# Last group's statistics and group G-2's accumulation moved to the end of the GNN block, with the FFN prologue reordered on ScalarE and TensorE

A Trainium2 kernel in raw Bass, reviewed for correctness before it was run.

## The reference

~~~python
import numpy as np
import jax
import jax.numpy as jnp
def _softmax(x, axis=-1):
    return jax.nn.softmax(x, axis=axis)
def _gelu(x):
    return jax.nn.gelu(x, approximate=True)
def _silu(x):
    return jax.nn.silu(x)
def _sigmoid(x):
    return jax.nn.sigmoid(x)
def _layernorm(x, axis=-1, eps=1e-5):
    m = jnp.mean(x, axis=axis, keepdims=True)
    v = jnp.var(x, axis=axis, keepdims=True)
    return (x - m) / jnp.sqrt(v + eps)
def _scatter_add(tgt, idx, src, axis=0):
    return tgt.at[idx].add(src)
def _segment_sum(src, seg, n):
    return jax.ops.segment_sum(src, seg, n)
kernel_name = 'mk_adj_ffn_d1_adj_256_57b0e8'
def setup_inputs(seed: int = 0):
    np.random.seed(seed)
    _w = jnp.asarray
    def _rec_inputs():
        import jax
        import jax.numpy as jnp
        _gk = jax.random.key(seed)
        x = -0.0002928 + 1 * jax.random.normal(jax.random.fold_in(_gk, 1), (128, 128, 256), jnp.float32)
        _a = jax.random.bernoulli(jax.random.fold_in(_gk, 2), 0.03125, (128, 128, 128))
        _a = jnp.logical_or(_a, jnp.swapaxes(_a, -1, -2))
        _a = jnp.logical_or(_a, jnp.eye(128, dtype=bool))
        _af = _a.astype(jnp.float32)
        _af = _af * jax.random.uniform(jax.random.fold_in(_gk, 3), (128, 128, 128), jnp.float32, 0.05, 1)
        adj = _af
        return x, adj
    x, adj = _rec_inputs()
    def _L0_gnn_setup():
        import jax, jax.numpy as jnp
        import numpy as np
        B, N, DIN, DOUT = (8, 2048, 256, 256)
        ALPHA = 0.2
        EPS = 1e-06
        key = jax.random.key(seed)
        k1, k2, k3, k4 = jax.random.split(key, 4)
        h = jax.random.normal(k1, (B, N, DIN), dtype=jnp.float32)
        adj = jax.random.uniform(k2, (B, N, N), dtype=jnp.float32)
        gain = 1.414
        limW = gain * np.sqrt(6.0 / (DIN + DOUT))
        W = jax.random.uniform(k3, (DIN, DOUT), minval=-limW, maxval=limW, dtype=jnp.float32)
        lima = gain * np.sqrt(6.0 / (2 * DOUT + 1))
        a = jax.random.uniform(k4, (2 * DOUT, 1), minval=-lima, maxval=lima, dtype=jnp.float32)
        return {'h': h, 'adj': adj, 'W': W, 'a': a}
    _L0_gnn_all = _L0_gnn_setup()
    _L0_gnn_in = {k: v for k, v in _L0_gnn_all.items() if k in ('W', 'a', )}
    del _L0_gnn_all
    def _L0_ffn_setup():
        import jax, jax.numpy as jnp
        import numpy as np
        BN_EPS = 0.001
        def _bn(h, g, b, m, v):
            return g * (h - m) * jax.lax.rsqrt(v + BN_EPS) + b
        key = jax.random.key(seed)
        ks = jax.random.split(key, 8)
        B, F, Df = (256, 64, 256)
        E, H, D = (8, 256, 256)
        s1 = 1.0 / np.sqrt(Df)
        s2 = 1.0 / np.sqrt(H)
        return {'x': jax.random.normal(ks[0], (B, F, Df), jnp.float32), 'Wr': jax.random.normal(ks[1], (Df, E), jnp.float32) * s1, 'br': jnp.zeros((E,), jnp.float32), 'W1': jax.random.normal(ks[2], (E, Df, H), jnp.float32) * s1, 'b1': jnp.zeros((E, H), jnp.float32), 'g1': jnp.ones((E, H), jnp.float32), 'be1': jnp.zeros((E, H), jnp.float32), 'm1': jnp.zeros((E, H), jnp.float32), 'v1': jnp.ones((E, H), jnp.float32), 'W2': jax.random.normal(ks[3], (E, H, H), jnp.float32) * s2, 'b2': jnp.zeros((E, H), jnp.float32), 'g2': jnp.ones((E, H), jnp.float32), 'be2': jnp.zeros((E, H), jnp.float32), 'm2': jnp.zeros((E, H), jnp.float32), 'v2': jnp.ones((E, H), jnp.float32), 'Wo': jax.random.normal(ks[4], (E, H, D), jnp.float32) * s2, 'bo': jnp.zeros((E, D), jnp.float32)}
    _L0_ffn_all = _L0_ffn_setup()
    _L0_ffn_in = {k: v for k, v in _L0_ffn_all.items() if k in ('Wr', 'br', 'W1', 'b1', 'g1', 'be1', 'm1', 'v1', 'W2', 'b2', 'g2', 'be2', 'm2', 'v2', 'Wo', 'bo', )}
    del _L0_ffn_all
    return {
        "x": x,
        "adj": adj,
        "L0_gnn_W": _L0_gnn_in["W"],
        "L0_gnn_a": _L0_gnn_in["a"],
        "L0_ffn_Wr": _L0_ffn_in["Wr"],
        "L0_ffn_br": _L0_ffn_in["br"],
        "L0_ffn_W1": _L0_ffn_in["W1"],
        "L0_ffn_b1": _L0_ffn_in["b1"],
        "L0_ffn_g1": _L0_ffn_in["g1"],
        "L0_ffn_be1": _L0_ffn_in["be1"],
        "L0_ffn_m1": _L0_ffn_in["m1"],
        "L0_ffn_v1": _L0_ffn_in["v1"],
        "L0_ffn_W2": _L0_ffn_in["W2"],
        "L0_ffn_b2": _L0_ffn_in["b2"],
        "L0_ffn_g2": _L0_ffn_in["g2"],
        "L0_ffn_be2": _L0_ffn_in["be2"],
        "L0_ffn_m2": _L0_ffn_in["m2"],
        "L0_ffn_v2": _L0_ffn_in["v2"],
        "L0_ffn_Wo": _L0_ffn_in["Wo"],
        "L0_ffn_bo": _L0_ffn_in["bo"],
    }
def reference(x, adj, L0_gnn_W, L0_gnn_a, L0_ffn_Wr, L0_ffn_br, L0_ffn_W1, L0_ffn_b1, L0_ffn_g1, L0_ffn_be1, L0_ffn_m1, L0_ffn_v1, L0_ffn_W2, L0_ffn_b2, L0_ffn_g2, L0_ffn_be2, L0_ffn_m2, L0_ffn_v2, L0_ffn_Wo, L0_ffn_bo):
    import jax
    import jax.numpy as jnp
    def _L0_gnn_ref(h, adj, W, a):
        import jax, jax.numpy as jnp
        import numpy as np
        B, N, DIN, DOUT = (8, 2048, 256, 256)
        ALPHA = 0.2
        EPS = 1e-06
        Wh = jnp.einsum('bnd,df->bnf', h, W)
        a1 = a[:DOUT, 0]
        a2 = a[DOUT:, 0]
        s1 = Wh @ a1
        s2 = Wh @ a2
        e = s1[:, :, None] + s2[:, None, :]
        e = jnp.where(e > 0, e, ALPHA * e)
        e = e + jnp.log(adj + EPS)
        alpha_w = jax.nn.softmax(e, axis=-1)
        h_prime = jnp.einsum('bij,bjf->bif', alpha_w, Wh)
        return h_prime
    def _L0_ffn_ref(x, Wr, br, W1, b1, g1, be1, m1, v1, W2, b2, g2, be2, m2, v2, Wo, bo):
        import jax, jax.numpy as jnp
        import numpy as np
        BN_EPS = 0.001
        def _bn(h, g, b, m, v):
            return g * (h - m) * jax.lax.rsqrt(v + BN_EPS) + b
        feat = jnp.mean(x, axis=0)
        w = jax.nn.softmax(feat @ Wr + br, axis=-1)
        h = jnp.einsum('bfd,edh->bfeh', x, W1) + b1
        h = jax.nn.relu(_bn(h, g1, be1, m1, v1))
        h = jnp.einsum('bfeh,ehk->bfek', h, W2) + b2
        h = jax.nn.relu(_bn(h, g2, be2, m2, v2))
        y = jnp.einsum('bfeh,ehd->bfed', h, Wo) + bo
        return jnp.einsum('bfed,fe->bfd', y, w)
    x = x + _L0_gnn_ref(_layernorm(x, axis=-1), adj, L0_gnn_W, L0_gnn_a)
    x = x + _L0_ffn_ref(_layernorm(x, axis=-1), L0_ffn_Wr, L0_ffn_br, L0_ffn_W1, L0_ffn_b1, L0_ffn_g1, L0_ffn_be1, L0_ffn_m1, L0_ffn_v1, L0_ffn_W2, L0_ffn_b2, L0_ffn_g2, L0_ffn_be2, L0_ffn_m2, L0_ffn_v2, L0_ffn_Wo, L0_ffn_bo)
    return x
_drawn_inputs = setup_inputs
def setup_inputs(seed=0):
    import zlib
    import numpy as np
    out = dict(_drawn_inputs(seed))
    spreads = {'L0_ffn_br': (0.0, 0.328),
     'L0_ffn_b1': (0.0, 0.558),
     'L0_ffn_g1': (1.0, 0.541),
     'L0_ffn_be1': (0.0, 0.576),
     'L0_ffn_m1': (0.0, 0.55),
     'L0_ffn_v1': (1.0, 0.6),
     'L0_ffn_b2': (0.0, 0.403),
     'L0_ffn_g2': (1.0, 0.2),
     'L0_ffn_be2': (0.0, 0.406),
     'L0_ffn_m2': (0.0, 0.408),
     'L0_ffn_v2': (1.0, 0.6),
     'L0_ffn_bo': (0.0, 0.298)}
    factors = {'L0_ffn_Wr': 2.917}
    for name, (base, spread) in spreads.items():
        noise = np.random.default_rng([zlib.crc32(name.encode()), seed]).standard_normal(out[name].shape)
        drawn = base * np.exp(spread * noise) if base else spread * noise
        out[name] = jnp.asarray(drawn.astype(out[name].dtype))
    for name, factor in factors.items():
        out[name] = (out[name] * factor).astype(out[name].dtype)
    return out
~~~

## The kernel before

This version passed the check below.

Parts that the change does not touch are left out, as marked.

~~~python
from contextlib import ExitStack
import concourse.bass as bass
from concourse import mybir
F32 = mybir.dt.float32
F32R = mybir.dt.float32r
ALU = mybir.AluOpType
ACT = mybir.ActivationFunctionType
AX_X = mybir.AxisListType.X
P = 128
LN_EPS = 1e-5
ADJ_EPS = 1e-6
BN_EPS = 1e-3
SLOPE = 0.2
def wait(eng, sem, value):
    if isinstance(value, int) and value <= 0:
        return
    eng.wait_ge(sem, value)
def adj_ffn(nc, x, adj, gnn_w, gnn_a, wr, br, w1, b1, g1, be1, m1, v1, w2, b2, g2, be2, m2, v2, wo, bo, out):
    B, N, D = x.shape
    E = wr.shape[1]
    C = D // P
    GB = 4
    T = GB * N
    G = B // GB
    HB = GB // 2
    EC = E * C
    NW = 3 * E
# ... lines 28 to 30 left out
    out_g = out.rearrange("(g b) n d -> g n b d", b=GB)
    x1_dram = nc.dram_tensor("x1_scratch", (G, P, GB * D), F32, kind="Internal").ap()
    with ExitStack() as ctx:
        def sb(name, shape, dt=F32, stack=ctx):
            return stack.enter_context(nc.sbuf_tensor(name, shape, dt))
        def sem(name, stack=ctx):
            return stack.enter_context(nc.semaphore(name))
        ident = sb("ident", [P, P])
        minus_half = sb("minus_half", [P, 2 * EC])
        eps_cols = sb("eps_cols", [P, GB])
        minus_one = sb("minus_one", [P, GB])
        w_hi = sb("w_hi", [P, NW, C, D], F32R)
        w_lo = sb("w_lo", [P, NW, C, D], F32R)
        bn_cols = sb("bn_cols", [P, 4, EC])
        acc = sb("acc", [P, GB, D])
        mean_rstd = sb("mean_rstd", [P, G, GB])
        wr_sb = sb("wr_sb", [P, C, E])
        br_sb = sb("br_sb", [P, E])
        bo_sb = sb("bo_sb", [E, D])
        x1 = [sb(f"x1_{i}", [P, GB, D]) for i in range(2)]
        rstd2 = [sb(f"rstd2_{i}", [P, GB]) for i in range(2)]
        x1t = sb("x1t", [P, GB, D])
        st = sb("st", [P, GB, 6])
        mv = sb("mv", [P, GB, 2])
        ve = sb("ve", [P, GB])
        rstd = sb("rstd", [P, GB])
        xnb = sb("xnb", [P, GB, D])
        xT_hi = sb("xT_hi", [P, C, T], F32R)
        xT_lo = sb("xT_lo", [P, C, T], F32R)
        ps_wide = ctx.enter_context(nc.psum_tensor("ps_wide", [P, 2 * C, T], F32))
        ps_l1 = ps_wide[:, 0:C, :]
        ps_l2 = ps_wide[:, C:2 * C, :]
        setup_done = sem("setup_done")
        l1_done = sem("l1_done")
        x1_stored = [sem(f"x1_stored{i}") for i in range(2)]
        x1_loaded = sem("x1_loaded")
        bnst = sem("bnst")
        stats_done = sem("stats_done")
        ve_done = sem("ve_done")
        rstd_done = sem("rstd_done")
        xnb_done = sem("xnb_done")
        xT_ready = sem("xT_ready")
        xhi_done = sem("xhi_done")
        xlo_done = sem("xlo_done")
        def load_x1(sp, t):
            wait(sp, xnb_done, t)
            sp.dma_start(x1t[:, :, :].rearrange("p b d -> p (b d)"), x1_dram[t]).then_inc(x1_loaded, 16)
        def tile_stats(dve, t):
            dve.wait_ge(x1_loaded, 16 * (t + 1))
            for b4 in range(GB):
                last = nc.vector.bn_stats(st[:, b4, :], x1t[:, b4, :])
            last.then_inc(bnst, 1)
        def tile_aggregate(t):
            for b4 in range(GB):
                last = nc.vector.bn_aggr(mv[:, b4, :], st[:, b4, :])
            last.then_inc(stats_done, 1)
        def tile_rstd(pool, t):
            pool.wait_ge(stats_done, t + 1)
            nc.gpsimd.tensor_tensor(ve[:, :], mv[:, :, 1], eps_cols[:, :], ALU.add).then_inc(ve_done, 1)
            pool.wait_ge(ve_done, t + 1)
            nc.gpsimd.tensor_tensor(rstd[:, :], ve[:, :], minus_half[:, 0:GB], ALU.pow).then_inc(rstd_done, 1)
        def tile_normalise(dve, t):
            dve.wait_ge(rstd_done, t + 1)
            dve.wait_ge(stats_done, t + 1)
            for b4 in range(GB):
                last = nc.vector.tensor_scalar(xnb[:, b4, :], x1t[:, b4, :], mv[:, b4, 0:1],
                                               rstd[:, b4:b4 + 1], ALU.subtract, ALU.mult)
            last.then_inc(xnb_done, 1)
        def tile_transpose(pe, t, ps_x):
            pe.wait_ge(xnb_done, t + 1)
            for c in range(C):
                for b4 in range(GB):
                    last = nc.tensor.transpose(ps_x[:, c, b4 * N:(b4 + 1) * N], xnb[:, b4, c * P:(c + 1) * P],
                                               ident[:, :])
            last.then_inc(xT_ready, 1)
        def tile_high(act, t, ps_x):
            act.wait_ge(xT_ready, t + 1)
            nc.scalar.activation(xT_hi[:, :, :], ps_x, ACT.Copy).then_inc(xhi_done, 1)
        def product(acc_ps, i, src_hi, src_lo, m, start, stop):
            cols = slice(m * P, (m + 1) * P)
            terms = [(w, s, c) for c in range(C) for w, s in ((w_hi, src_hi), (w_hi, src_lo), (w_lo, src_hi))]
            for n, (w, s, c) in enumerate(terms):
                mm = nc.tensor.matmul(acc_ps, w[:, i, c, cols], s[:, c, :], start=start and n == 0,
                                      stop=stop and n == len(terms) - 1)
            return mm
        def tile_low(dve, t, ps_x):
            dve.wait_ge(xhi_done, t + 1)
            nc.vector.tensor_tensor(xT_lo[:, :, :], ps_x, xT_hi[:, :, :].bitcast(F32),
                                    ALU.subtract).then_inc(xlo_done, 1)
        with ExitStack() as sa:
            def sba(name, shape, dt=F32):
                return sb(name, shape, dt, sa)
            def ps(name, shape):
                return sa.enter_context(nc.psum_tensor(name, shape, F32))
            w_stage = [sba(f"w_stage{i}", [P, C, D]) for i in range(2)]
            bn_rows = sba("bn_rows", [EC, 2, 5, P])
            bn_in = sba("bn_in", [P, 2, 5, EC])
            bn_tmp = sba("bn_tmp", [P, 4, 2, EC])
            a_rows = sba("a_rows", [2 * C, P])
            a_cols = sba("a_cols", [P, 2 * C])
            gw = sba("gw", [P, C, D + 2])
# ... lines 132 to 215 left out
            N_SMALL = 10 + 3
# ... lines 217 to 236 left out
            BN_STEP = 0
# ... lines 238 to 243 left out
            def _(sp):
# ... lines 245 to 259 left out
                def step(g, layer=None):
# ... lines 261 to 264 left out
                    if exists(b):
                        wait(sp, x1_done, num(b) + 1)
                        sp.dma_start(x1_dram[num(b)], x1[b[1]][:, :, :].rearrange("p b d -> p (b d)")
                                     ).then_inc(x1_stored[b[1]], 16)
                    r = ago(g, 1)
                    if exists(r):
                        wait(sp, x1_done, num(r) - 1)
                        sp.dma_start(res[r[1]][:, :, :], x_g[num(r)]).then_inc(res_loaded[r[1]], 16)
                    if exists(g):
# ... lines 274 to 291 left out
            def _(pool):
# ... lines 293 to 301 left out
                def rstd_1(g):
# ... lines 303 to 306 left out
                    nc.gpsimd.tensor_tensor(neg_mean1[:, :], mv1[p][:, :, 0], minus_one[:, :],
                                            ALU.mult).then_inc(ve1_done, 1)
                    pool.wait_ge(ve1_done, num(g) + 1)
                    nc.gpsimd.tensor_tensor(rstd1[p][:, :], ve1[:, :], minus_half[:, 0:GB],
                                            ALU.pow).then_inc(rstd1_done, 1)
                    pool.wait_ge(rstd1_done, num(g) + 1)
                    nc.gpsimd.tensor_tensor(nb1[p][:, :], neg_mean1[:, :], rstd1[p][:, :],
                                            ALU.mult).then_inc(nb1_done, 1)
                def batch_norm_constants():
                    pool.wait_ge(bn_copied, 1)
                    exps = minus_half[:, :].rearrange("p (l n) -> p l n", l=2)
                    scale = bn_cols[:, 0:4:2, :]
                    shift = bn_cols[:, 1:4:2, :]
                    nc.gpsimd.tensor_scalar(bn_tmp[:, 0], bn_in[:, :, 4, :], BN_EPS, None, ALU.add).then_inc(bn_step, 1)
                    nc.gpsimd.tensor_tensor(bn_tmp[:, 2], bn_in[:, :, 1, :], bn_in[:, :, 3, :],
                                            ALU.subtract).then_inc(bn_step, 1)
                    pool.wait_ge(bn_step, 3)
                    nc.gpsimd.tensor_tensor(bn_tmp[:, 1], bn_tmp[:, 0], exps, ALU.pow).then_inc(bn_step, 1)
                    pool.wait_ge(bn_step, 4)
                    nc.gpsimd.tensor_tensor(scale, bn_in[:, :, 0, :], bn_tmp[:, 1], ALU.mult).then_inc(bn_step, 1)
                    pool.wait_ge(bn_step, 5)
                    nc.gpsimd.tensor_tensor(bn_tmp[:, 3], bn_tmp[:, 2], scale, ALU.mult).then_inc(bn_step, 1)
                    pool.wait_ge(bn_step, 6)
                    nc.gpsimd.tensor_tensor(shift, bn_tmp[:, 3], bn_in[:, :, 2, :], ALU.add)
                def step(g):
# ... lines 332 to 339 left out
                    if exists(h):
                        pool.wait_ge(x1s_low_done, num(h) + 1)
                        wait(pool, acc_low_done, num(h))
                        nc.gpsimd.tensor_tensor(acc[:, :HB, :], acc[:, :HB, :], x1s_low[:, :, :],
                                                ALU.add).then_inc(acc_low_done, 1)
                    t = ago(g, 3)
                    if exists(t):
                        p = t[1]
                        pool.wait_ge(stats2_done, num(t) + 1)
                        wait(pool, acc_high_done, num(t))
                        nc.gpsimd.tensor_tensor(ve2[:, :], mv2[p][:, :, 1], eps_cols[:, :],
                                                ALU.add).then_inc(ve2_done, 1)
                        pool.wait_ge(ve2_done, num(t) + 1)
                        nc.gpsimd.tensor_tensor(rstd2[p][:, :], ve2[:, :], minus_half[:, 0:GB],
                                                ALU.pow).then_inc(rstd2_done, 1)
                        pool.wait_ge(rstd2_done, num(t) + 1)
                        nc.gpsimd.tensor_tensor(mean_rstd[:, num(t), :], mv2[p][:, :, 0], rstd2[p][:, :],
                                                ALU.mult).then_inc(mr2_done, 1)
                    if exists(t) and not is_step(t, G - 2):
                        wait(pool, acc_high_done, num(t))
                        nc.gpsimd.tensor_tensor(x1s_high[:, :, :], x1[p][:, HB:, :],
                                                rstd2[p][:, HB:, None].to_broadcast([P, HB, D]),
                                                ALU.mult).then_inc(x1s_high_done, 1)
                        pool.wait_ge(x1s_high_done, num(t) + 1)
                        nc.gpsimd.tensor_tensor(acc[:, HB:, :], acc[:, HB:, :], x1s_high[:, :, :],
                                                ALU.add).then_inc(acc_high_done, 1)
                    i = matrix(g)
                    if i is not None:
# ... lines 368 to 372 left out
            def _(act):
# ... lines 374 to 387 left out
                def step(g):
# ... lines 389 to 395 left out
                    if exists(t):
                        act.wait_ge(rstd2_done, num(t) + 1)
                        wait(act, acc_low_done, num(t))
                        for b4 in range(HB):
                            last = nc.scalar.activation(x1s_low[:, b4, :], x1[t[1]][:, b4, :], ACT.Copy,
# ... lines 401 to 436 left out
            def _(dve):
# ... lines 438 to 444 left out
                def stats_2(g, b4):
                    if b4 == 0:
                        wait(dve, stats2_done, num(g))
                        dve.wait_ge(x1_done, num(g) + 1)
                    part = nc.vector.bn_stats(st2[:, b4, :], x1[g[1]][:, b4, :])
                    if b4 == GB - 1:
# ... lines 451 to 459 left out
                def step(g):
# ... lines 461 to 469 left out
                    if exists(a):
# ... lines 471 to 486 left out
                        nc.vector.scalar_tensor_tensor(out=exp_bias[r][:, 1, :], in0=wh[r][:, :, D], scalar=SLOPE,
                                                       in1=neg_m[:, :], op0=ALU.mult,
                                                       op1=ALU.add).then_inc(bias_done, 1)
                    for _ in range(GB):
                        stats_part()
# ... lines 492 to 514 left out
                    if exists(b):
# ... lines 516 to 521 left out
                        for b4 in range(GB):
                            if b4 == HB:
                                dve.wait_ge(h_ready, num(b) + 1)
                            last = nc.vector.scalar_tensor_tensor(out=x1[q][:, b4, :], in0=ps_h[:, b4, :],
                                                                  scalar=rinv[:, b4:b4 + 1], in1=res[q][:, b4, :],
                                                                  op0=ALU.mult, op1=ALU.add)
                            if b4 == HB - 1:
                                last.then_inc(x1_low_done, 1)
                        last.then_inc(x1_done, 1)
                    s2_group = exists(b) and not is_step(b, G - 1)
                    if exists(a):
# ... lines 533 to 539 left out
                        wait(dve, pT_ready, num(a))
                        nc.vector.scalar_tensor_tensor(out=p_sb[:, :, :], in0=adj_sb[r][:, :, :], scalar=ADJ_EPS,
                                                       in1=e_max[:, :, :], op0=ALU.add,
                                                       op1=ALU.mult).then_inc(p_done, 1)
                        if s2_group:
                            stats_2(b, 1)
                        if is_step(g, G):
                            tile_low(dve, 0, ps_x0)
                        dve.wait_ge(p_done, num(a) + 1)
                        wait(dve, rinv_done, num(a))
                        nc.vector.tensor_reduce(rowsum[:, :], p_sb[:, :, :], AX_X, ALU.add).then_inc(rowsum_done, 1)
                    if s2_group:
                        for b4 in range(2 if exists(a) else 0, GB):
                            stats_2(b, b4)
                over_groups(dve, step)
            @block.tensor
            def _(pe):
                pe.wait_ge(setup_done, 1)
                pe.wait_ge(proj_loaded, 2 * 16)
                for m in range(C):
                    for c in range(C):
                        nc.tensor.transpose(ps_h[:, m, c * P:(c + 1) * P], gw[:, c, m * P:(m + 1) * P], ident[:, :])
                nc.tensor.transpose(ps_s[:, 0, 0:2 * C], a_rows[:, :], ident[0:2 * C, 0:2 * C]).then_inc(proj_T, 1)
                pe.wait_ge(proj_T_copied, 1)
                a_pair = a_cols[:, :].rearrange("p (k m) -> p m k", k=2)
                for c in range(C):
                    for m in range(C):
                        last = nc.tensor.matmul(ps_s[:, 1, 2 * c:2 * c + 2], gwT[:, m, c * P:(c + 1) * P],
                                                a_pair[:, m, :], start=(m == 0), stop=(m == C - 1))
                last.then_inc(va_ready, 1)
                def project(g, graphs):
# ... lines 571 to 575 left out
                def step(g):
# ... lines 577 to 602 left out
                    if exists(b):
                        pe.wait_ge(pT_copied, num(b) + 1)
                        pe.wait_ge(wh_copied, num(b) + 1)
                        wait(pe, x1_done, num(b))
                        pe.wait_ge(xnT_copied, min(num(g) + 1, G) if isinstance(g[0], int) else num(g) + 1)
                        for b4 in range(GB):
# ... lines 609 to 615 left out
                    if exists(nxt):
                        pe.wait_ge(xn_done, num(nxt) + 1)
                        wait(pe, xnT_copied, num(nxt))
                        for c in range(C):
                            wait(pe, (x1_low_done, x1_done)[c], num(b) + 1)
                            for b4 in range(GB):
                                last = nc.tensor.transpose(ps_xT[:, c, b4 * N:(b4 + 1) * N],
                                                           xn[:, b4, c * P:(c + 1) * P], ident[:, :])
                        last.then_inc(xnT_ready, 1)
                    if is_step(g, BN_STEP - 1):
                        pe.wait_ge(small_loaded, 16 * N_SMALL)
                        for r in range(10):
                            last = nc.tensor.transpose(ps_bn[:, r, :], bn_rows[:, r // 5, r % 5, :],
                                                       ident[0:EC, 0:EC])
                        last.then_inc(bn_T, 1)
                over_groups(pe, step)
                pe.wait_ge(xlo_done, 1)
                for m in range(C):
                    product(ps_l1[:, m, :], 0, xT_hi, xT_lo, m, True, True).then_inc(l1_done, 1)
        with ExitStack() as sbk:
            def sbb(name, shape, dt=F32):
                return sb(name, shape, dt, sbk)
            def psb(name, shape):
                return sbk.enter_context(nc.psum_tensor(name, shape, F32))
            last_st = sbb("last_st", [P, GB, 6])
            last_mv = sbb("last_mv", [P, GB, 2])
            last_ve = sbb("last_ve", [P, GB])
            feat_sum = sbb("feat_sum", [P, D])
            mean_sum = sbb("mean_sum", [P, 1])
            feat = sbb("feat", [P, D])
            featT = sbb("featT", [P, C, P])
            logits = sbb("logits", [P, E])
            neg_max = sbb("neg_max", [P, 1])
            e_w = sbb("e_w", [P, E])
            e_sum = sbb("e_sum", [P, 1])
            e_rinv = sbb("e_rinv", [P, 1])
            w_node = sbb("w_node", [P, E])
            w_nodeT = sbb("w_nodeT", [E, P])
            w_bc = sbb("w_bc", [P, E, P])
            bias_out = sbb("bias_out", [P, D])
            h1 = sbb("h1", [P, C, T])
            h1_hi = [sbb(f"h1_hi{i}", [P, C, T], F32R) for i in range(2)]
            h1_lo = [sbb(f"h1_lo{i}", [P, C, T], F32R) for i in range(2)]
            h2 = sbb("h2", [P, C, T])
            h2w = sbb("h2w", [P, C, T])
            h2_hi = [sbb(f"h2_hi{i}", [P, C, T], F32R) for i in range(2)]
            h2_lo = [sbb(f"h2_lo{i}", [P, C, T], F32R) for i in range(2)]
            resb = sbb("resb", [P, GB, D])
            out_sb = sbb("out_sb", [P, GB, D])
            ps_y = psb("ps_y", [P, GB, D])
            ps_t = psb("ps_t", [P, C * T])
            ps_t_x = ps_t[:, :].rearrange("p (c n) -> p c n", c=C)
            def semb(name):
                return sem(name, sbk)
            last_bnst = semb("last_bnst")
            last_stats_done = semb("last_stats_done")
            last_ve_done = semb("last_ve_done")
            last_rstd_done = semb("last_rstd_done")
            mean_rstd_done = semb("mean_rstd_done")
            acc_done = semb("acc_done")
            feat_sum_done = semb("feat_sum_done")
            feat_done = semb("feat_done")
            featT_ready = semb("featT_ready")
            featT_copied = semb("featT_copied")
            logits_ready = semb("logits_ready")
            logits_done = semb("logits_done")
            neg_max_done = semb("neg_max_done")
            e_w_done = semb("e_w_done")
            e_sum_done = semb("e_sum_done")
            e_rinv_done = semb("e_rinv_done")
            w_node_done = semb("w_node_done")
            w_rows_ready = semb("w_rows_ready")
            w_bc_done = semb("w_bc_done")
            w_nodeT_ready = semb("w_nodeT_ready")
            w_nodeT_copied = semb("w_nodeT_copied")
# ... lines 691 to 737 left out
            def _(pool):
                def first():
                    p = (G - 1) % 2
                    pool.wait_ge(last_stats_done, 1)
                    nc.gpsimd.tensor_tensor(last_ve[:, :], last_mv[:, :, 1], eps_cols[:, :],
                                            ALU.add).then_inc(last_ve_done, 1)
                    pool.wait_ge(last_ve_done, 1)
                    nc.gpsimd.tensor_tensor(rstd2[p][:, :], last_ve[:, :], minus_half[:, 0:GB],
                                            ALU.pow).then_inc(last_rstd_done, 1)
                    pool.wait_ge(last_rstd_done, 1)
                    nc.gpsimd.tensor_tensor(mean_rstd[:, G - 1, :], last_mv[:, :, 0], rstd2[p][:, :],
                                            ALU.mult).then_inc(mean_rstd_done, 1)
                    pool.wait_ge(bias_out_done, 1)
                def body(t, last):
# ... lines 752 to 754 left out
                    nc.gpsimd.tensor_tensor(resb[:, :, :], resb[:, :, :],
                                            bias_out[:, None, :].to_broadcast([P, GB, D]),
                                            ALU.add).then_inc(resb_done, 1)
                over_tiles(pool, first, body)
            @block.scalar
            def _(act):
                def relu(u, psum, ready, h, done, row):
# ... lines 762 to 767 left out
                    last.then_inc(done, 1)
                def relu_1(u):
                    wait(act, lo1_done, uno(u))
                    relu(u, ps_l1, l1_done, h1, r1_done, 0)
                def high_1(u):
                    act.wait_ge(r1_done, uno(u) + 1)
                    wait(act, l2_done, 2 * (uno(u) - 1))
                    nc.scalar.activation(h1_hi[u[1] % 2][:, :, :], h1[:, :, :], ACT.Copy).then_inc(hi1_done, 1)
                def layer_1(u):
                    relu_1(u)
                    high_1(u)
                def relu_2(u):
                    wait(act, m2_done, uno(u))
                    relu(u, ps_l2, l2_done, h2, r2_done, 2)
                def high_2(u):
                    act.wait_ge(m2_done, uno(u) + 1)
                    wait(act, l3_done, uno(u) - 1)
                    nc.scalar.activation(h2_hi[u[1] % 2][:, :, :], h2w[:, :, :], ACT.Copy).then_inc(hi2_done, 1)
                def layer_2(u):
                    relu_2(u)
                    high_2(u)
                def first():
                    layer_1((0, 0))
                    layer_1((0, 1))
                    relu_2((0, 0))
                    relu_1((0, 2))
                    act.wait_ge(featT_ready, 1)
                    nc.scalar.activation(featT[:, :, :], ps_t[:, 0:D].rearrange("p (c n) -> p c n", c=C),
                                         ACT.Copy, scale=1.0 / B).then_inc(featT_copied, 1)
                    high_1((0, 2))
                    act.wait_ge(neg_max_done, 1)
                    nc.scalar.activation(e_w[:, :], logits[:, :], ACT.Exp, bias=neg_max[:, :]).then_inc(e_w_done, 1)
                    act.wait_ge(w_rows_ready, 1)
                    nc.scalar.activation(w_bc[:, :, :], ps_y[:, :, :].rearrange("p b (e n) -> p (b e) n", n=P),
                                         ACT.Copy).then_inc(w_bc_done, 1)
                    high_2((0, 0))
                    act.wait_ge(w_nodeT_ready, 1)
                    nc.scalar.activation(w_nodeT[:, :], ps_t[0:E, 0:P], ACT.Copy).then_inc(w_nodeT_copied, 1)
                    layer_2((0, 1))
                    act.wait_ge(bias_ready, 1)
                    nc.scalar.activation(bias_out[:, :], ps_t[:, T:T + D], ACT.Copy).then_inc(bias_out_done, 1)
                def body(t, last):
                    for u1, u2, u3, s in steps(t, last):
                        if u1:
                            layer_1(u1)
                        if s == E - 3 and not last:
                            wait(act, l1_done, 2 * E * (t + 1))
                            tile_high(act, t + 1, ps_t_x)
                        if u2:
                            layer_2(u2)
                over_tiles(act, first, body)
            @block.vector
            def _(dve):
                def layer_1(u):
                    dve.wait_ge(hi1_done, uno(u) + 1)
                    p = u[1] % 2
                    nc.vector.tensor_tensor(h1_lo[p][:, :, :], h1[:, :, :], h1_hi[p][:, :, :].bitcast(F32),
                                            ALU.subtract).then_inc(lo1_done, 1)
                def layer_2(u):
                    e, p = u[1], u[1] % 2
                    dve.wait_ge(r2_done, uno(u) + 1)
                    wait(dve, lo2_done, uno(u))
                    nc.vector.tensor_tensor(h2w[:, :, :].rearrange("p c (b n) -> p (c b) n", n=N),
                                            h2[:, :, :].rearrange("p c (b n) -> p (c b) n", n=N),
                                            w_bc[:, e:e + 1, :].to_broadcast([P, C * GB, N]),
                                            ALU.mult).then_inc(m2_done, 1)
                    dve.wait_ge(hi2_done, uno(u) + 1)
                    nc.vector.tensor_tensor(h2_lo[p][:, :, :], h2w[:, :, :], h2_hi[p][:, :, :].bitcast(F32),
                                            ALU.subtract).then_inc(lo2_done, 1)
                def out_add(t):
                    dve.wait_ge(l3_done, E * (t + 1))
                    dve.wait_ge(resb_done, t + 1)
                    wait(dve, out_stored, 16 * t)
                    nc.vector.tensor_tensor(out_sb[:, :, :], ps_y[:, :, :], resb[:, :, :], ALU.add).then_inc(out_done, 1)
                def first():
                    def add_group(p):
                        for b4 in range(GB):
                            last = nc.vector.scalar_tensor_tensor(out=acc[:, b4, :], in0=x1[p][:, b4, :],
                                                                  scalar=rstd2[p][:, b4:b4 + 1], in1=acc[:, b4, :],
                                                                  op0=ALU.mult, op1=ALU.add)
                        last.then_inc(acc_done, 1)
                    for b4 in range(GB):
                        last = nc.vector.bn_stats(last_st[:, b4, :], x1[(G - 1) % 2][:, b4, :])
                    last.then_inc(last_bnst, 1)
                    dve.wait_ge(last_bnst, 1)
                    for b4 in range(GB):
                        last = nc.vector.bn_aggr(last_mv[:, b4, :], last_st[:, b4, :])
                    last.then_inc(last_stats_done, 1)
                    add_group((G - 2) % 2)
                    layer_1((0, 0))
                    dve.wait_ge(acc_done, 1)
                    dve.wait_ge(last_rstd_done, 1)
                    add_group((G - 1) % 2)
                    dve.wait_ge(mean_rstd_done, 1)
                    nc.vector.reduce_sum(mean_sum[:, :], mean_rstd[:, :, :].rearrange("p g b -> p (g b)"), AX_X)
                    dve.wait_ge(acc_done, 2)
                    nc.vector.tensor_reduce(feat_sum[:, :], acc[:, :, :].rearrange("p b d -> p d b"), AX_X,
                                            ALU.add).then_inc(feat_sum_done, 1)
                    dve.wait_ge(feat_sum_done, 1)
                    nc.vector.tensor_scalar(feat[:, :], feat_sum[:, :], mean_sum[:, :], None,
                                            ALU.subtract).then_inc(feat_done, 1)
                    layer_1((0, 1))
                    dve.wait_ge(logits_ready, 1)
                    nc.vector.tensor_tensor(logits[:, :], ps_t[:, T:T + E], br_sb[:, :], ALU.add).then_inc(logits_done, 1)
                    dve.wait_ge(logits_done, 1)
                    nc.vector.tensor_reduce(neg_max[:, :], logits[:, :], AX_X, ALU.max,
# ... lines 874 to 879 left out
                    nc.vector.tensor_scalar(w_node[:, :], e_w[:, :], e_rinv[:, :], None,
                                            ALU.mult).then_inc(w_node_done, 1)
                    layer_1((0, 2))
                    dve.wait_ge(w_bc_done, 1)
                    layer_2((0, 0))
                    layer_2((0, 1))
                def body(t, last):
                    for u1, u2, u3, s in steps(t, last):
# ... lines 888 to 894 left out
                        if u1:
                            layer_1(u1)
                        if s == E - 3 and not last:
                            tile_low(dve, t + 1, ps_t_x)
                        if s == 2 and not last:
                            tile_aggregate(t + 1)
                        if u2:
                            layer_2(u2)
                over_tiles(dve, first, body)
            @block.tensor
            def _(pe):
                def layer_1(u):
                    t, e = u
                    if e == 0:
                        pe.wait_ge(xlo_done, t + 1)
                    wait(pe, r1_done, uno(u))
                    for m in range(C):
                        product(ps_l1[:, m, :], e, xT_hi, xT_lo, m, True, True).then_inc(l1_done, 1)
                def layer_2(u):
                    e = u[1]
                    pe.wait_ge(lo1_done, uno(u) + 1)
# ... lines 916 to 922 left out
                        wait(pe, out_done, t)
                    i, hi, lo = 2 * E + e, h2_hi[e % 2], h2_lo[e % 2]
                    per_bank = T // D
                    for b4 in range(GB):
                        cols = slice(b4 * N, (b4 + 1) * N)
                        terms = [(h, w, c) for c in range(C) for h, w in ((hi, w_hi), (hi, w_lo), (lo, w_hi))]
                        for n, (h, w, c) in enumerate(terms):
                            mm = nc.tensor.matmul(ps_y[:, b4, :], h[:, c, cols], w[:, i, c, :],
                                                  start=(e == 0 and n == 0 and b4 % per_bank == 0),
                                                  stop=(e == E - 1 and n == len(terms) - 1
                                                        and b4 % per_bank == per_bank - 1))
                    mm.then_inc(l3_done, 1)
                def first():
                    layer_1((0, 1))
                    layer_2((0, 0))
                    layer_1((0, 2))
                    pe.wait_ge(feat_done, 1)
                    for c in range(C):
                        last = nc.tensor.transpose(ps_t[:, c * P:(c + 1) * P], feat[:, c * P:(c + 1) * P],
                                                   ident[:, :])
                    last.then_inc(featT_ready, 1)
                    pe.wait_ge(featT_copied, 1)
                    for c in range(C):
                        last = nc.tensor.matmul(ps_t[:, T:T + E], featT[:, c, :], wr_sb[:, c, :],
                                                start=(c == 0), stop=(c == C - 1))
                    last.then_inc(logits_ready, 1)
                    layer_2((0, 1))
                    pe.wait_ge(w_node_done, 1)
                    w_rows = ps_y[:, :, :].rearrange("p b (e n) -> p (b e) n", n=P)
                    for e in range(E):
                        last = nc.tensor.matmul(w_rows[:, e, :], w_node[:, e:e + 1].to_broadcast([P, P]),
                                                ident[:, :], start=True, stop=True)
                    last.then_inc(w_rows_ready, 1)
                    nc.tensor.transpose(ps_t[0:E, 0:P], w_node[:, :], ident[:, :]).then_inc(w_nodeT_ready, 1)
                    pe.wait_ge(w_nodeT_copied, 1)
                    nc.tensor.matmul(ps_t[:, T:T + D], w_nodeT[:, :], bo_sb[:, :], start=True,
                                     stop=True).then_inc(bias_ready, 1)
                    pe.wait_ge(w_bc_done, 1)
                    layer_3((0, 0))
                def body(t, last):
                    for u1, u2, u3, s in steps(t, last):
                        if u1:
                            layer_1(u1)
                        if s == 4 and not last:
                            wait(pe, xlo_done, t + 1)
                            if isinstance(t, int) and t == 0:
                                pe.wait_ge(bias_out_done, 1)
                            tile_transpose(pe, t + 1, ps_t_x)
                        if u2:
                            layer_2(u2)
                        if u3:
                            layer_3(u3)
                over_tiles(pe, first, body)
_INS = ["x", "adj", "L0_gnn_W", "L0_gnn_a", "L0_ffn_Wr", "L0_ffn_br", "L0_ffn_W1", "L0_ffn_b1", "L0_ffn_g1",
        "L0_ffn_be1", "L0_ffn_m1", "L0_ffn_v1", "L0_ffn_W2", "L0_ffn_b2", "L0_ffn_g2", "L0_ffn_be2", "L0_ffn_m2",
        "L0_ffn_v2", "L0_ffn_Wo", "L0_ffn_bo"]
def kernel(**inputs):
# ... lines 980 to 984 left out
    for name in _INS:
        a = _np.ascontiguousarray(inputs[name])
        arrays[f"in_{name}"] = a
        args.append(nc.dram_tensor(f"in_{name}", a.shape, mybir.dt.from_np(a.dtype), kind="ExternalInput").ap())
    out = nc.dram_tensor("out_0", inputs["x"].shape, F32, kind="ExternalOutput").ap()
# ... lines 990 to 993 left out
~~~

## The change

The change shortens the critical path into the expert FFN. The LayerNorm statistics of the last group and the feature-sum contribution of group G-2 now run on VectorE at the tail of the graph-attention block, while TensorE is still finishing that block. In the FFN prologue, the router chain's feature transpose, logits and softmax are issued ahead of the third expert's first layer, and its weight broadcast ahead of the second expert's second layer. Buffers and semaphores that now span both blocks move to the outer scope.

~~~diff
--- before.py
+++ after.py
@@ -42,8 +42,10 @@
         w_hi = sb("w_hi", [P, NW, C, D], F32R)
         w_lo = sb("w_lo", [P, NW, C, D], F32R)
         bn_cols = sb("bn_cols", [P, 4, EC])
         acc = sb("acc", [P, GB, D])
+        last_st = sb("last_st", [P, GB, 6])
+        last_mv = sb("last_mv", [P, GB, 2])
         mean_rstd = sb("mean_rstd", [P, G, GB])
         wr_sb = sb("wr_sb", [P, C, E])
         br_sb = sb("br_sb", [P, E])
         bo_sb = sb("bo_sb", [E, D])
@@ -62,8 +64,11 @@
         ps_l2 = ps_wide[:, C:2 * C, :]
         setup_done = sem("setup_done")
         l1_done = sem("l1_done")
         x1_stored = [sem(f"x1_stored{i}") for i in range(2)]
+        last_bnst = sem("last_bnst")
+        last_stats_done = sem("last_stats_done")
+        acc_done = sem("acc_done")
         x1_loaded = sem("x1_loaded")
         bnst = sem("bnst")
         stats_done = sem("stats_done")
         ve_done = sem("ve_done")
@@ -112,8 +117,14 @@
             for n, (w, s, c) in enumerate(terms):
                 mm = nc.tensor.matmul(acc_ps, w[:, i, c, cols], s[:, c, :], start=start and n == 0,
                                       stop=stop and n == len(terms) - 1)
             return mm
+        def add_group(p):
+            for b4 in range(GB):
+                last = nc.vector.scalar_tensor_tensor(out=acc[:, b4, :], in0=x1[p][:, b4, :],
+                                                      scalar=rstd2[p][:, b4:b4 + 1], in1=acc[:, b4, :],
+                                                      op0=ALU.mult, op1=ALU.add)
+            last.then_inc(acc_done, 1)
         def tile_low(dve, t, ps_x):
             dve.wait_ge(xhi_done, t + 1)
             nc.vector.tensor_tensor(xT_lo[:, :, :], ps_x, xT_hi[:, :, :].bitcast(F32),
                                     ALU.subtract).then_inc(xlo_done, 1)
@@ -551,8 +562,20 @@
                     if s2_group:
                         for b4 in range(2 if exists(a) else 0, GB):
                             stats_2(b, b4)
                 over_groups(dve, step)
+                dve.wait_ge(x1_done, G)
+                for b4 in range(GB):
+                    last = nc.vector.bn_stats(last_st[:, b4, :], x1[(G - 1) % 2][:, b4, :])
+                last.then_inc(last_bnst, 1)
+                dve.wait_ge(last_bnst, 1)
+                for b4 in range(GB):
+                    last = nc.vector.bn_aggr(last_mv[:, b4, :], last_st[:, b4, :])
+                last.then_inc(last_stats_done, 1)
+                dve.wait_ge(acc_low_done, G - 2)
+                dve.wait_ge(acc_high_done, G - 2)
+                dve.wait_ge(rstd2_done, G - 1)
+                add_group((G - 2) % 2)
             @block.tensor
             def _(pe):
                 pe.wait_ge(setup_done, 1)
                 pe.wait_ge(proj_loaded, 2 * 16)
@@ -636,10 +659,8 @@
             def sbb(name, shape, dt=F32):
                 return sb(name, shape, dt, sbk)
             def psb(name, shape):
                 return sbk.enter_context(nc.psum_tensor(name, shape, F32))
-            last_st = sbb("last_st", [P, GB, 6])
-            last_mv = sbb("last_mv", [P, GB, 2])
             last_ve = sbb("last_ve", [P, GB])
             feat_sum = sbb("feat_sum", [P, D])
             mean_sum = sbb("mean_sum", [P, 1])
             feat = sbb("feat", [P, D])
@@ -666,14 +687,11 @@
             ps_t = psb("ps_t", [P, C * T])
             ps_t_x = ps_t[:, :].rearrange("p (c n) -> p c n", c=C)
             def semb(name):
                 return sem(name, sbk)
-            last_bnst = semb("last_bnst")
-            last_stats_done = semb("last_stats_done")
             last_ve_done = semb("last_ve_done")
             last_rstd_done = semb("last_rstd_done")
             mean_rstd_done = semb("mean_rstd_done")
-            acc_done = semb("acc_done")
             feat_sum_done = semb("feat_sum_done")
             feat_done = semb("feat_done")
             featT_ready = semb("featT_ready")
             featT_copied = semb("featT_copied")
@@ -788,16 +806,15 @@
                     high_2(u)
                 def first():
                     layer_1((0, 0))
                     layer_1((0, 1))
-                    relu_2((0, 0))
-                    relu_1((0, 2))
                     act.wait_ge(featT_ready, 1)
                     nc.scalar.activation(featT[:, :, :], ps_t[:, 0:D].rearrange("p (c n) -> p c n", c=C),
                                          ACT.Copy, scale=1.0 / B).then_inc(featT_copied, 1)
-                    high_1((0, 2))
+                    relu_2((0, 0))
                     act.wait_ge(neg_max_done, 1)
                     nc.scalar.activation(e_w[:, :], logits[:, :], ACT.Exp, bias=neg_max[:, :]).then_inc(e_w_done, 1)
+                    layer_1((0, 2))
                     act.wait_ge(w_rows_ready, 1)
                     nc.scalar.activation(w_bc[:, :, :], ps_y[:, :, :].rearrange("p b (e n) -> p (b e) n", n=P),
                                          ACT.Copy).then_inc(w_bc_done, 1)
                     high_2((0, 0))
@@ -839,22 +856,8 @@
                     dve.wait_ge(resb_done, t + 1)
                     wait(dve, out_stored, 16 * t)
                     nc.vector.tensor_tensor(out_sb[:, :, :], ps_y[:, :, :], resb[:, :, :], ALU.add).then_inc(out_done, 1)
                 def first():
-                    def add_group(p):
-                        for b4 in range(GB):
-                            last = nc.vector.scalar_tensor_tensor(out=acc[:, b4, :], in0=x1[p][:, b4, :],
-                                                                  scalar=rstd2[p][:, b4:b4 + 1], in1=acc[:, b4, :],
-                                                                  op0=ALU.mult, op1=ALU.add)
-                        last.then_inc(acc_done, 1)
-                    for b4 in range(GB):
-                        last = nc.vector.bn_stats(last_st[:, b4, :], x1[(G - 1) % 2][:, b4, :])
-                    last.then_inc(last_bnst, 1)
-                    dve.wait_ge(last_bnst, 1)
-                    for b4 in range(GB):
-                        last = nc.vector.bn_aggr(last_mv[:, b4, :], last_st[:, b4, :])
-                    last.then_inc(last_stats_done, 1)
-                    add_group((G - 2) % 2)
                     layer_1((0, 0))
                     dve.wait_ge(acc_done, 1)
                     dve.wait_ge(last_rstd_done, 1)
                     add_group((G - 1) % 2)
@@ -934,9 +937,8 @@
                     mm.then_inc(l3_done, 1)
                 def first():
                     layer_1((0, 1))
                     layer_2((0, 0))
-                    layer_1((0, 2))
                     pe.wait_ge(feat_done, 1)
                     for c in range(C):
                         last = nc.tensor.transpose(ps_t[:, c * P:(c + 1) * P], feat[:, c * P:(c + 1) * P],
                                                    ident[:, :])
@@ -945,16 +947,17 @@
                     for c in range(C):
                         last = nc.tensor.matmul(ps_t[:, T:T + E], featT[:, c, :], wr_sb[:, c, :],
                                                 start=(c == 0), stop=(c == C - 1))
                     last.then_inc(logits_ready, 1)
-                    layer_2((0, 1))
+                    layer_1((0, 2))
                     pe.wait_ge(w_node_done, 1)
                     w_rows = ps_y[:, :, :].rearrange("p b (e n) -> p (b e) n", n=P)
                     for e in range(E):
                         last = nc.tensor.matmul(w_rows[:, e, :], w_node[:, e:e + 1].to_broadcast([P, P]),
                                                 ident[:, :], start=True, stop=True)
                     last.then_inc(w_rows_ready, 1)
                     nc.tensor.transpose(ps_t[0:E, 0:P], w_node[:, :], ident[:, :]).then_inc(w_nodeT_ready, 1)
+                    layer_2((0, 1))
                     pe.wait_ge(w_nodeT_copied, 1)
                     nc.tensor.matmul(ps_t[:, T:T + D], w_nodeT[:, :], bo_sb[:, :], start=True,
                                      stop=True).then_inc(bias_ready, 1)
                     pe.wait_ge(w_bc_done, 1)
~~~

## The check

The check is the build for the chip, then a run in the instruction-level simulator with its race detector on. The run must end, and the outputs must be finite and agree with the reference within bounds. The ways it can end:

A. it passes
B. a data race: two accesses to the same memory (SBUF, PSUM or DRAM) that nothing orders, a PSUM bank conflict among them
C. a semaphore race: a wait that different increments can meet, or an increment or clear that is not ordered with a wait and can change what the wait sees
D. deadlock or hang: instructions wait on each other for ever, whether the build finds the cycle, the simulator stops, or the run times out
E. NaN or inf turns up in an output or on the way
F. wrong values: finite, but they differ from the reference by more than the check allows
G. a read of memory that was never written or still holds another tile's data, or an access out of bounds
H. the build refuses the kernel: no space, an operand or instruction that the hardware rules do not allow, or a check of the builder such as low-precision accumulation
I. the chip stops the program with an error

## The review, before the run

Sizes: G=32, E=8, C=2, T=512, GB=4, HB=2.

**VectorE tail: `acc` (the place deserving least trust).** GpSimd writes `acc` in two halves during the loop, and `add_group((G - 2) % 2)` now reads and rewrites it in the same block. The old block boundary no longer separates them, so the three waits carry the ordering.
- `acc_high_done`: one increment per t except G-2, under `not is_step(t, G - 2)`. Group G-1 has no `stats_2`, so t covers 0..30 and the total is 30 = G-2. The wait is exact.
- `acc_low_done`: one increment per h. `add_group` covers all four graphs of group 30 and the earlier version was correct, so the low half covers 0..29. That is 30 increments. The step lines are hidden, so this count is inferred.
- `rstd2_done`: one increment per t in 0..30, 31 = G-1. `rstd2[0]` therefore holds group 30, and nothing rewrites it afterwards.

**`x1`.** `dve.wait_ge(x1_done, G)` covers both buffers, because all 32 increments come from earlier VectorE instructions. The remaining readers (SP store, ScalarE, GpSimd) do not conflict with reads.

**Tail progress.** Every producer behind these waits needs only VectorE work issued inside `over_groups`. No cycle forms.

**Moved objects.**
- `last_bnst` and `last_stats_done` each reach 1. `acc_done` reaches 1 in the first block and 2 in the second, matching its waits.
- The old allocations are removed, so no name is duplicated.
- `add_group` closes over outer tensors only.
- The first block gains 96+32 bytes per partition. The outer buffers total roughly 130 KB against about 208 KB usable, and the visible scratch tensors are small.

**Prologue, deadlock trace.**
1. PE `layer_1((0,1))` needs r1=1. `layer_2((0,0))` needs lo1=1.
2. ScalarE runs two `layer_1` calls, needing lo1=1 and l1=4, then waits on `featT_ready`. That needs `feat_done`, which VectorE reaches after lo1=1 and GpSimd's rstd. None of these needs a later ScalarE step.
3. Logits follow `featT_copied`. VectorE first finishes `layer_1((0,1))` with hi1=2, already issued.
4. `relu_2((0,0))` needs l2=2, already issued on PE. The exponential then releases `w_node`.
5. PE `layer_1((0,2))` needs r1=2 and sits before the `w_node_done` wait. ScalarE's `layer_1((0,2))` needs lo1=2, l1=6, l2=2, all available.
6. VectorE reaches lo1=3, then waits on `w_bc_done`, which follows `w_rows_ready`.
7. PE `layer_2((0,1))` comes after the `w_nodeT` transpose and needs lo1=2 and the release of `ps_l2` by r2=1. ScalarE reads `w_nodeT` before relu (0,1), so PE's `w_nodeT_copied` wait is met.
8. `layer_3((0,0))` needs lo2=1, reached after `high_2((0,0))`. Closed.

**PSUM banks.**
- `ps_t` bank 0: the feat transposes are read by ScalarE, and PE waits on `featT_copied`. The `w_nodeT` transpose comes later.
- `ps_t` bank 1: VectorE reads the logits before `w_node_done`, and PE has passed that wait before the bias matmul.
- `ps_y`: `w_rows` is read by ScalarE, and `pe.wait_ge(w_bc_done, 1)` precedes `layer_3`.
- `ps_l1`: guarded by `r1_done` at `uno(u)`.
- `ps_l2`: the guard is in hidden lines, but `body` needs the same one on every pass.

**SBUF reuse.**
- `h1`: guarded by `lo1_done`.
- `h1_hi[0]` for expert 2: waits `l2_done` ≥ 2. `h1_lo[0]` inherits this through `hi1_done` = 3.
- `h2`: guarded by `m2_done`. `h2w`: by `hi2_done` and `lo2_done`.

**Seam into `body`.** Each engine leaves `first()` having issued the same set of units as before, so the `uno`-based counts still hold.

**Numerics.** The operations are the same and the accumulation order into `acc` is unchanged.

Chances: A 91%, B 3%, C 1%, D 2%, E 0.5%, F 1%, G 0.5%, H 1%, I 0%.
Forecast: A

## The result

The version passed the check.

## Which parts matter

Each of these was run through the same check:

- the change without its part at lines 797 to 856 (from `high_1((0, 2))`) of the kernel before: failed with a data race ("RaceCondition: Single-core race (core 0) / READ(last_st) without proper synchronization with prior op WRITE(last_st) which is DVE instruction #946, but this READ is only synchronized with DVE instructions through #945. / Prior Instruction I-2724 : DVE BNStats out=[dt.float32@last_st_set:[[24, 128], [1, 6]]] in=[dt.float32@x1_1_set:[[1024, 128], [1, 256]]] ")

## Why

**Statistics of the last group.** In the tail, the fourth `bn_stats` carries `last.then_inc(last_bnst, 1)`, and `dve.wait_ge(last_bnst, 1)` holds back `bn_aggr`. This works because the semaphore starts the tail at 0 and ends at 1. Program order on VectorE is not enough: the Trainium skill's page "VectorE: DVE Perf Modes" says consecutive VectorE operations do not make a read after a write safe.

The run with a part left out bears on this place. It kept the new tail but also the old copy in VectorE's `first()`. The tail had already raised `last_bnst` to 1, so the old copy's wait for 1 could be met before its own `bn_stats` finished. The tool reported "READ(last_st) without proper synchronization with prior op WRITE(last_st) which is DVE instruction #946". The reported input, `x1_1_set`, fits `x1[(G - 1) % 2]` with G = 32. Both copies have these operands, so the message alone does not name the copy. The tail copy is also in the version that passed, so the second copy is the natural reading. The move is not safe while the old copy stays as it was written.

That variant also lacked `relu_2((0, 0))` and `relu_1((0, 2))` on ScalarE, and would have added group 30 to `acc` twice. The tool's message names neither.

**`acc`.** GpSimd updates both halves in the same block in which VectorE now runs `add_group((G - 2) % 2)`.
- `dve.wait_ge(acc_high_done, G - 2)`: t covers 0..30 and `not is_step(t, G - 2)` drops 30, leaving 30 increments.
- `dve.wait_ge(acc_low_done, G - 2)`: the total must reach 30, since the run ended. A 31st increment would mean group 30's low half was counted twice, already wrong before the change.
- `dve.wait_ge(rstd2_done, G - 1)`: 31 increments, so `rstd2[0]` holds group 30.

GpSimd also runs `wait(pool, acc_high_done, num(t))` before group 30's `rstd2`, so the `rstd2_done` wait implies the `acc_high_done` wait. For the low half no such wait on GpSimd is shown. Group 29's add to `acc[:, :HB, :]` stands before group 30's `rstd2` in GpSimd's program order, and the `acc_low_done` wait orders it directly. Whether the program order would stand in for that wait was not run.

**`acc_done`.** The tail raises it to 1. In the next block, `dve.wait_ge(acc_done, 1)` precedes the second `add_group`, and `dve.wait_ge(acc_done, 2)` precedes the reduction into `feat_sum`.

**ScalarE and TensorE order.** On TensorE, `pe.wait_ge(featT_copied, 1)` now stands before `layer_1((0, 2))`. On ScalarE, the `featT` copy stands before its own `layer_1((0, 2))`, so the copy never waits for expert 2. Had ScalarE kept `relu_1((0, 2))` ahead of the copy, ScalarE would stand there waiting for expert 2's `l1_done`. TensorE, at its earlier `featT_copied` wait, would be waiting for ScalarE's later copy. That is a cycle (not run).

**PSUM.** `ps_y` holds the broadcast rows until `pe.wait_ge(w_bc_done, 1)`, which precedes `layer_3((0, 0))`. In `ps_t`, the second transpose comes after `featT_copied`. The bias matmul comes after `w_node_done`, hence after VectorE has read the logits.

**Not settled.** No run drops one of the three tail waits or separates the two engines' reordering. Those explanations rest on the counts, the code order and the pass.

## On a chip

No chip run is shown, so neither behaviour on silicon nor the hoped-for shorter critical path is confirmed. The Trainium skill's page "SBUF — State Buffer" says a VectorE instruction with two SBUF inputs and a GpSimd instruction that reads SBUF block each other on the shared read interface. `add_group` can therefore stall against concurrent GpSimd work; that costs time, not correctness.

## The review in hindsight

The forecast was right. The deciding step was treating `acc` as the place of least trust because the old block boundary no longer separates GpSimd's updates from VectorE's. The review then counted 30, 30 and 31 increments against the three new waits, and marked the low-half count as inferred because the lines defining h are left out.

The line "`last_bnst` and `last_stats_done` each reach 1" is the count that the run with a part left out confirms from the other side. With a second copy of the statistics the count is already 1 when that copy begins, so its wait for 1 orders nothing, and the race detector stops the run.

The prologue trace was also sound: it followed the waits across TensorE, ScalarE, VectorE and GpSimd instead of judging each list alone. It did not note that GpSimd's own `acc_high_done` wait makes the tail's wait on that semaphore redundant, while no such GpSimd wait is shown for the low half. That is an omission, not an error.

## What to carry to other kernels

When work moves from one block to an earlier one, delete the old copy and recount every semaphore it increments: a wait for 1 orders nothing in a second pass if the first pass already raised the count. Two VectorE instructions in order still need a wait or an explicit drain between a write and the read of it. List which accesses the block boundary used to separate, and find a wait with an exact count for each.
